# A change to a kernel

A Trainium2 kernel in raw Bass. Each change is traced through the code before it is run; then its result is given, and at the end why.

## The inputs

The reference program's inputs, by name, type and shape:

~~~text
L0_attn_X: float32 [2, 1024, 256]
L0_attn_ln_g: float32 [256]
L0_attn_ln_b: float32 [256]
L0_attn_Wq: float32 [256, 256]
L0_attn_bq: float32 [256]
L0_attn_Wk: float32 [256, 256]
L0_attn_bk: float32 [256]
L0_attn_Wv: float32 [256, 256]
L0_attn_bv: float32 [256]
L0_attn_Wo: float32 [256, 256]
L0_attn_bo: float32 [256]
L0_ffn_U: float32 [8, 256, 64]
L0_ffn_V: float32 [8, 64, 256]
L0_ffn_W1: float32 [256, 256]
L0_ffn_b1: float32 [256]
L0_ffn_W2: float32 [256, 8]
L0_ffn_b2: float32 [8]
~~~

## The kernel

This version passes the check below. Parts that the changes do not touch are left out, as marked.

~~~python
from contextlib import ExitStack
import concourse.bass as bass
from concourse import mybir
ALU = mybir.AluOpType
ACT = mybir.ActivationFunctionType
AX = mybir.AxisListType
F32 = mybir.dt.float32
BF16 = mybir.dt.bfloat16
F32R = mybir.dt.float32r
I32 = mybir.dt.int32
P = 128
HEADS = 16
DH = 16
HPG = 4
VW = 32
CHUNK = 512
TPC = CHUNK // P
LN_EPS = 1e-5
MASKED = -1e30
FLT_MAX = 3.4028235e38
RSQRT_MAGIC = float(0x5F3759DF)
DVE_RING, ACT_RING = 4, 3
STACKS = 4
PROBS = 3
TERMS, PARTS = 6, 3
ROWS = TERMS * DH
RES = 3
def max_units(tiles):
    units = []
    for t in range(tiles):
        for k0 in range(0, (t + 1) * P, CHUNK):
            w = min(CHUNK, (t + 1) * P - k0)
            n = 4 if w == P else 2 if w == 2 * P else 1
            units += [(t, k0, w, tuple(range(j, j + n)), k0 + w == (t + 1) * P) for j in range(0, HPG, n)]
    return units
def on_vector(g, unit):
    return g >= 2 and unit[4] and len(unit[3]) == 1
def block_units(tiles, g, c):
    mine = [u for u, unit in enumerate(max_units(tiles)) if unit[0] // TPC == c]
    if g == c == 0:
        mine.sort(key=lambda u: max_units(tiles)[u][3][-1] >= HPG // 2)
    return mine
def score_steps(tiles):
    return [(c, kt, max(kt * P, c * CHUNK), kt == TPC * (c + 1) - 1)
            for c in range(tiles // TPC) for kt in range(TPC * (c + 1))]
# ... lines 46 to 56 left out
    order, issued, due = [], 0, []
# ... lines 58 to 71 left out
    def target(k):
        for (k0, n0), (k1, n1) in zip(course, course[1:]):
            if k < k1:
                return n0 + (n1 - n0) * (k - k0) / (k1 - k0)
        return len(todo)
    issue_max(course[0][1])
    opening, order = order, []
# ... lines 79 to 99 left out
    for ev in order:
# ... lines 101 to 111 left out
def woven(*lists):
    at = sorted(((i + 0.5) / len(l), n, i) for n, l in enumerate(lists) for i in range(len(l)))
    return [lists[n][i] for _, n, i in at]
def drained_twice(b, rest, g):
    rest = [ev for ev in rest if ev not in (("drain", b, g, 1), ("turn", b, g, 1))]
    drain2, turn2 = ([(kind, b, p) for p in range(2)] for kind in ("drain2", "turn2"))
    return rest + drain2, turn2
def program_order(batches, groups, tiles, parts):
    C = tiles // TPC
    ks, pairs = range(parts), range(0, tiles, 2)
    def chunk_tiles(c):
        return range(c * TPC, (c + 1) * TPC)
    def begin(b, c):
        return ([("xt", b, c, k) for k in ks] + [("qk", b, m, c, w) for m in ks for w in range(2)]
                + [("stack", b, 0, c)])
    def residual(b, c):
        return [("ot", b, c, k) for k in ks] + [
            ("r1", b, t) for t in pairs if t in chunk_tiles(c)] + [("ln2", b, c * TPC, TPC)]
    def mixture(b, c):
        return ([("x1t", b, c, k) for k in ks], [("h", b, c, k) for k in ks] + [("lg", b, c), ("weigh", b, c)])
    def maps(b, c):
        ts = chunk_tiles(c)
        o = [[("vx", b, t)] * (t in ts) + [("avt", b, t - 1)] * (t - 1 in ts) + [("u", b, t - 2)] * (t - 2 in ts)
             for t in range(ts[0], ts[-1] + 3)]
        return [e for part in o for e in part]
    half = len(pairs) // 2
    vs = [[("v", b, t) for t in pairs] for b in range(batches)]
    third = [[("ln3", b, c * TPC, TPC) for c in range(C)] for b in range(batches)]
    order = ([("load", 0)] + [("ln1", 0, c * TPC, TPC) for c in range(C)] + begin(0, 0) + [("stack", 0, 1, 0)]
             + begin(0, 1)[:parts] + vs[0][:2])
    for b in range(batches):
        nb = b + 1
        res = [residual(b, c) for c in range(C)]
        mix = [mixture(b, c) for c in range(C)]
# ... lines 146 to 163 left out
        opening, rest = attention_order(b, groups, tiles, beside)
# ... lines 165 to 168 left out
        else:
            order += qks[:3] + woven(qks[3:-1], before[:5], opening[:5]) + qks[-1:]
            order += woven(before[5:], opening[5:], vs[b][:1]) + third[b - 1][1:] + vs[b][1:]
        if nb == batches:
            rest, turn2 = drained_twice(b, rest, groups - 1)
        order += rest
        turned, mixed = mix[1]
        ot, (r4, r6, n) = res[1][:parts], res[1][parts:]
        if nb < batches:
            first, second = begin(nb, 0), begin(nb, 1)
            before = m[1]
            qk, (here, xt, later) = first[parts:-1], (first[-1:], second[:parts], [("stack", nb, 1, 0)])
            order += qk[:1] + ot + m[0][8:10] + [r4, r6, n] + qk[1:2] + m[0][10:11] + qk[2:3] + [("load", nb)] + turned
            order += qk[3:] + here + later + xt + mixed[:-2] + m[0][11:] + mixed[-2:] + third[b][:1] + [("alpha", b, 1)]
        else:
            ot, x1t, h, lg, weigh, alpha = ([(kind, b, p) for p in range(2)] for kind in ("ot2", "x1t2", "h2", "lg2", "weigh2", "alpha2"))
            norm = [("ln2", b, TPC + 2 * p, 2) for p in range(2)]
            avt2, avt3, u1, u2, u3 = m[0][7], m[0][9], m[0][8], m[0][10], m[0][11]
            order += [*turn2, u1, *ot, r4, avt3, norm[0], r6, x1t[0], norm[1], u2, h[0], x1t[1], lg[0], weigh[0], u3, alpha[0], h[1]]
            order += [*m[1][:1], lg[1], weigh[1], *m[1][1:2], alpha[1]]
            order += third[b][:1] + m[1][2:7] + [("ln3", b, TPC, 1)] + m[1][7:9] + [("ln3", b, TPC + 1, 1)]
            order += m[1][9:] + [("ln3", b, TPC + 2, 2)]
    return order
def block_kernel(nc, x, vecs, rows, wq, wk, wv, wo, w1, w2, vt, ut, out):
    NB, S, D = x.shape
    T = S // P
    C = S // CHUNK
    KC = D // P
    E = w2.shape[1]
    ER = vt.shape[1]
    RC = ER // P
    G = HEADS // HPG
    units, steps = max_units(T), score_steps(T)
    U, ST = len(units), len(steps)
    order = with_parts(program_order(NB, G, T, KC))
# ... lines 204 to 207 left out
    with ExitStack() as ctx:
        def sb(name, shape, dt=F32):
            return ctx.enter_context(nc.sbuf_tensor(name, shape, dt))
        def sem(name):
            return ctx.enter_context(nc.semaphore(name))
# ... lines 213 to 215 left out
        w_1 = sb("w_1", [P, 2, KC, D], F32R)
        w_2 = sb("w_2", [P, KC, E])
        v_t = sb("v_t", [P, 2, KC, ER], F32R)
        u_t = sb("u_t", [P, RC, D])
        cols = sb("cols", [P, 5, KC])
        flat = sb("flat", [P, 2 * D + E])
# ... lines 222 to 226 left out
        x_in = sb("x_in", [P, T, D])
        x1 = sb("x1", [P, T, D])
# ... lines 229 to 245 left out
        rstd = sb("rstd", [P, T])
        shift = sb("shift", [P, T])
        eps = sb("eps", [P, 1])
        root = sb("root", [P, len(quick), 2, TPC])
        lg = sb("lg", [P, C, TPC, E])
        le = sb("le", [P, C, TPC, E])
        sm = sb("sm", [P, C, TPC])
        alpha = sb("alpha", [P, C, TPC, E])
        o_t = h_t = sb("o_t", [P, KC, CHUNK])
        x1_t = sb("x1_t", [P, 2, KC, CHUNK], F32R)
        avx = sb("avx", [P, 2, ER])
        avt = sb("avt", [P, 2, ER])
# ... lines 258 to 262 left out
        xt = pr[2][:].rearrange("p (c k) s -> p c k s", c=C)
        ps = ctx.enter_context(nc.psum_tensor("ps", [P, 8, CHUNK], F32))
# ... lines 265 to 268 left out
        s_w = {n: sem(f"s_w_{n}") for n in ("qk", "v", "o", "1", "2", "vt", "ut")}
# ... lines 270 to 280 left out
        s_log = sem("s_log")
        s_root = sem("s_root")
        s_shift = sem("s_shift")
        s_xh = sem("s_xh")
        s_act_full = sem("s_act_full")
        s_act_free = sem("s_act_free")
        s_dve_full = sem("s_dve_full")
        s_dve_free = sem("s_dve_free")
        s_weight_near = sem("s_weight_near")
        s_weight_far = sem("s_weight_far")
        s_near = sem("s_near")
# ... lines 292 to 300 left out
        s_x1 = sem("s_x1_done")
        s_logits = sem("s_logits")
        s_weighed = sem("s_weighed")
        s_y = sem("s_y")
        s_out = sem("s_out")
        def count(*kinds):
            return {ev: n + 1 for n, ev in enumerate(e for e in order if e[0] in kinds)}
        n_act = count("xt", "v", "score", "rows", "ot", "h", "avt", "ot2", "h2")
        n_dve = count("qk", "fold", "max", "turn", "r1", "lg", "x1t", "vx", "u", "turn2", "lg2", "x1t2")
        n_near, n_halve, n_far = count("x1t", "x1t2"), count("halve"), count("far")
        n_high, n_part = count("qk"), count("part")
        n_weigh = count("weigh", "weigh2")
        n_variance = count("ln1", "r1", "u")
        n_root = {ev: n + 1 for n, ev in enumerate(quick)}
        shared = [ev for ev in quick if ev[1] == NB - 1 and ev[3] == 2]
        n_shift = {ev: n + 1 for n, ev in enumerate(shared)}
        def normalised(kind):
            done = [e for e in order if e[0] == kind]
            return {ev: sum(e[3] for e in done[:n + 1]) for n, ev in enumerate(done)}
        n_ln1, n_ln2, n_ln3 = normalised("ln1"), normalised("ln2"), normalised("ln3")
        n_logits = count("lg", "lg2")
        n_split, n_rows = count("split"), count("rows")
        n_value, n_drain = count("value"), count("drain", "drain2")
        drains = list(n_drain)
        on_diagonal = [s for s, (c, kt, q0, _) in enumerate(steps) if q0 == kt * P]
        n_causal = {ev: n + 1 for n, ev in enumerate(e for e in order if e[0] == "value" and e[3] in on_diagonal)}
        LOADS = 16 * 6
        first_unit, first_of_half = set(), {}
        for g in range(G):
            for c in range(C):
                mine = block_units(T, g, c)
                first_unit.add((g, mine[0]))
                for h in range(2):
                    u = next(u for u in mine if any(j // 2 == h for j in units[u][3]))
                    first_of_half.setdefault((g, u), []).append(h)
        def turn_of(drain):
            return (drain[0].replace("drain", "turn"), *drain[1:])
        def pair(p):
            return slice(2 * p * P, 2 * (p + 1) * P)
        def act_bank(ev):
            return ps[:, DVE_RING + (n_act[ev] - 1) % ACT_RING, :]
        def dve_bank(ev):
            return ps[:, (n_dve[ev] - 1) % DVE_RING, :]
        def probs(b, g, s):
            return pr[(n_value["value", b, g, s] - 1) % PROBS]
        def xh(b, c):
            return early_xh[c] if b else pr[0][:, 2 * c:2 * c + 2].rearrange("p h (t d) -> p (h t) d", d=D)
        def stored(b):
            return sum(ev[1] < b for ev in n_ln3)
        def part(w, c, n):
            return parts(w, c)[:, n]
        def parts(w, c):
            return qk_raw[:, w, c].bitcast(BF16).rearrange("p (n m s) -> p n m s", n=PARTS, m=KC)
        def stack_of(b, g):
            return (b * G + g) % STACKS
        def last_step(c):
            return [s for s in range(ST) if steps[s][0] == c][-1]
        def span(c):
            return slice(c * CHUNK, (c + 1) * CHUNK)
        def tile(t):
            return slice(t * P, (t + 1) * P)
# ... lines 362 to 364 left out
            def weight(dst, src, name):
                sp.dma_start(dst, src.rearrange("(k p) n -> p k n", p=P)).then_inc(s_w[name], 16)
# ... lines 367 to 426 left out
        def _(pool):
# ... lines 428 to 445 left out
            for ev in order:
# ... lines 447 to 459 left out
                if kind == "value" and ev in n_causal:
                    _, _, g, s = ev
                    q0 = steps[s][2]
                    blk = probs(b, g, s)[:, :, q0 % CHUNK:q0 % CHUNK + P]
                    pool.wait_ge(s_act_free, n_act["score", b, g, s, HPG - 1])
                    pool.affine_select(out=blk, in_=blk, compare_op=ALU.is_ge, fill=0.0, base=0,
                                       pattern=[[0, HPG], [1, P]], channel_multiplier=-1).then_inc(s_causal, 1)
        @block.scalar
        def _(act):
            nc.scalar.preload_act_table_set("natural_log_exp_and_others")
            act.wait_ge(s_one_minus, 1)
            def constant_rows(i):
                nc.scalar.activation(stk[i][ROWS:ROWS + PARTS].rearrange("p c h s -> p (c h s)").bitcast(F32),
                                     minus[ROWS:ROWS + PARTS, :].bitcast(F32).to_broadcast([PARTS, C * HPG * CHUNK // 2]),
                                     ACT.Copy).then_inc(s_minus, 1)
            constant_rows(0)
            for ev in order:
                kind, b = ev[:2]
                if ev in n_root:
                    first, second = root[:, n_root[ev] - 1, 0, :ev[3]], root[:, n_root[ev] - 1, 1, :ev[3]]
                    before = {"ln1": ev, "ln2": ("r1", b, ev[2] + ev[3] - 2), "ln3": ("u", b, ev[2] + ev[3] - 1)}[kind]
                    act.wait_ge(s_eps, 1)
                    act.wait_ge(s_variance, n_variance[before])
                    nc.scalar.activation(first, mv[:, ev[2]:ev[2] + ev[3], 1], ACT.Ln, bias=eps[:, 0:1]).then_inc(s_log, 1)
                    act.wait_ge(s_log, n_root[ev])
                    nc.scalar.activation(second, first, ACT.Exp, scale=-0.5).then_inc(s_root, 1)
                    if ev in n_shift:
                        t = ev[2] + 1
                        src, dst, sem_ = (x_in, x1, s_x1) if kind == "ln2" else (x1, y, s_y)
                        act.wait_ge(s_shift, n_shift[ev])
                        nc.scalar.activation(dst[:, t, :], src[:, t, :], ACT.Identity, scale=rstd[:, t:t + 1], bias=shift[:, t:t + 1]).then_inc(sem_, 1)
                    if ev == quick[0]:
                        constant_rows(1)
                        act.wait_ge(s_cols, 16)
                if kind == "v" and b == 0 and ev[2] in (0, 2):
                    constant_rows(2 + ev[2] // 2)
                if kind == "halve":
                    _, _, name, k = ev
                    whole, split = split_weights[name]
                    act.wait_ge(s_w[name], 16)
                    nc.scalar.activation(split[:, 0, k], whole[:, k], ACT.Copy).then_inc(s_weight_near, 1)
                if kind == "x1t":
                    _, _, c, k = ev
                    act.wait_ge(s_dve_full, n_dve[ev])
                    nc.scalar.activation(x1_t[:, 0, k, :], dve_bank(ev), ACT.Copy).then_inc(s_near, 1)
                if kind in ("xt", "ot", "h"):
                    _, _, c, k = ev
                    act.wait_ge(s_act_full, n_act[ev])
                    if kind == "xt":
                        ins = nc.scalar.activation(xt[:, c, k, :], act_bank(ev), ACT.Identity,
# ... lines 510 to 547 left out
                if kind == "drain":
# ... lines 549 to 551 left out
                    if n > 2:
                        act.wait_ge(s_dve_full, n_dve[turn_of(drains[n - 3])])
                    nc.scalar.activation(av_raw[:, n % 2, :], values_bank, ACT.Copy).then_inc(s_drain, 1)
                if kind == "drain2":
                    p = ev[2]
                    act.wait_ge(s_value, n_value["value", b, G - 1, ST - 1])
                    n = n_drain[ev]
                    act.wait_ge(s_dve_full, n_dve[turn_of(drains[n - 3])])
                    nc.scalar.activation(av_raw[:, n % 2, pair(p)], values_bank[:, pair(p)], ACT.Copy).then_inc(s_drain, 1)
                if kind == "ot2":
                    p = ev[2]
                    act.wait_ge(s_act_full, n_act[ev])
                    nc.scalar.activation(o_t[:, :, pair(p)], act_bank(ev).rearrange("p (k s) -> p k s", k=KC), ACT.Copy).then_inc(s_act_free, 1)
                if kind == "x1t2":
                    p = ev[2]
                    act.wait_ge(s_dve_full, n_dve[ev])
                    nc.scalar.activation(x1_t[:, 0, :, pair(p)], dve_bank(ev).rearrange("p (k s) -> p k s", k=KC), ACT.Copy).then_inc(s_near, 1)
                if kind == "h2":
                    p = ev[2]
                    act.wait_ge(s_act_full, n_act[ev])
                    for k in range(KC):
                        ins = nc.scalar.activation(h_t[:, k, pair(p)], act_bank(ev)[:, k * 2 * P:(k + 1) * 2 * P], ACT.Relu, bias=cols[:, 4, k:k + 1])
                    ins.then_inc(s_act_free, 1)
                if kind == "weigh2":
                    p = ev[2]
                    act.wait_ge(s_logits, n_logits["lg2", b, p])
                    nc.scalar.activation(le[:, 1, 2 * p:2 * p + 2], lg[:, 1, 2 * p:2 * p + 2], ACT.Exp).then_inc(s_weighed, 1)
                if kind == "weigh":
                    c = ev[2]
                    act.wait_ge(s_logits, n_logits["lg", b, c])
                    nc.scalar.activation(le[:, c], lg[:, c], ACT.Exp).then_inc(s_weighed, 1)
                if kind == "avt":
                    t = ev[2]
                    act.wait_ge(s_act_full, n_act[ev])
                    if t >= 2:
                        act.wait_ge(s_dve_full, n_dve["u", b, t - 2])
                    nc.scalar.activation(avt[:, t % 2, :], act_bank(ev), ACT.Copy).then_inc(s_act_free, 1)
        @block.vector
        def _(dve):
            done = [0]
            def link(ins):
                done[0] += 1
                ins.then_inc(s_dve, 1)
                dve.wait_ge(s_dve, done[0])
            def refine_rstd(ts, ev):
                first = root[:, n_root[ev] - 1, 1, :len(ts)]
                v, t, i = (nv[:, n, :len(ts)] for n in range(3))
                span_ = slice(ts[0], ts[-1] + 1)
                link(nc.vector.tensor_scalar(v, mv[:, span_, 1], LN_EPS, None, ALU.add))
                dve.wait_ge(s_root, n_root[ev])
                link(nc.vector.tensor_tensor(t, first, first, ALU.mult))
                link(nc.vector.scalar_tensor_tensor(i, t, -0.5, v, ALU.mult, ALU.mult))
                link(nc.vector.scalar_tensor_tensor(rstd[:, span_], i, 1.5, first, ALU.add, ALU.mult))
            def make_rstd(ts):
                v, i, yy, t = (nv[:, n, :len(ts)] for n in range(4))
                span_ = slice(ts[0], ts[-1] + 1)
                link(nc.vector.tensor_scalar(v, mv[:, span_, 1], LN_EPS, None, ALU.add))
                link(nc.vector.tensor_scalar(i.bitcast(I32), v.bitcast(I32), 1, None, ALU.logical_shift_right))
                link(nc.vector.tensor_scalar(yy.bitcast(I32), i.bitcast(I32), -1.0, RSQRT_MAGIC, ALU.mult, ALU.add))
                for step in range(3):
                    link(nc.vector.tensor_tensor(t, yy, yy, ALU.mult))
                    link(nc.vector.scalar_tensor_tensor(i, t, -0.5, v, ALU.mult, ALU.mult))
                    dst = rstd[:, span_] if step == 2 else yy
                    link(nc.vector.scalar_tensor_tensor(dst, i, 1.5, yy, ALU.add, ALU.mult))
            def statistics(ts, src, ev):
                for t in ts:
                    if kind == "ln1" and b == 0 and t % 2 == 0:
                        dve.wait_ge(s_x[t // 2], 16)
                    ins = nc.vector.bn_stats(st6[:, t, :], src[:, t - ts[0], :])
                link(ins)
                for t in ts:
                    ins = nc.vector.bn_aggr(mv[:, t, :], st6[:, t, :])
                ins.then_inc(s_variance, 1)
                dve.wait_ge(s_variance, n_variance[ev])
            def normalise(ts, dst, src, sem_, ev):
                if ev in n_root:
                    refine_rstd(ts, ev)
                else:
                    make_rstd(ts)
                if ev in n_shift:
                    t = ts[-1]
                    nc.vector.scalar_tensor_tensor(shift[:, t:t + 1], mv[:, t, 0:1], -1.0, rstd[:, t:t + 1], ALU.mult, ALU.mult).then_inc(s_shift, 1)
                for t in ts[:1] if ev in n_shift else ts:
                    nc.vector.tensor_scalar(dst[:, t - ts[0], :], src[:, t - ts[0], :], mv[:, t, 0:1], rstd[:, t:t + 1],
                                            ALU.subtract, ALU.mult).then_inc(sem_, 1)
            for ev in order:
# ... lines 638 to 699 left out
                if kind == "turn":
# ... lines 701 to 706 left out
                    nc.vector.tensor_tensor(
                        o_sb[:, c * TPC:(c + 1) * TPC, g * HPG * DH:(g + 1) * HPG * DH].rearrange(
                            "p t (h d) -> p t h d", h=HPG),
                        o4[:, :, :, 0:DH], rs[:].unsqueeze(3).to_broadcast([P, TPC, HPG, DH]),
                        ALU.mult).then_inc(s_dve_free, 1)
                if kind == "turn2":
                    p = ev[2]
                    dve.wait_ge(s_dve_full, n_dve[ev])
                    o4 = dve_bank(ev)[:, 0:2 * P].rearrange("p (t h v) -> p t h v", t=2, h=HPG)
                    inverse = rs[:, 2 * p:2 * p + 2]
                    link(nc.vector.reciprocal(inverse, o4[:, :, :, DH]))
                    nc.vector.tensor_tensor(
                        o_sb[:, TPC + 2 * p:TPC + 2 * p + 2, (G - 1) * HPG * DH:].rearrange("p t (h d) -> p t h d", h=HPG),
                        o4[:, :, :, 0:DH], inverse.unsqueeze(3).to_broadcast([P, 2, HPG, DH]), ALU.mult).then_inc(s_dve_free, 1)
                if kind == "x1t2":
                    p = ev[2]
                    dve.wait_ge(s_near, n_near[ev])
                    nc.vector.tensor_tensor(x1_t[:, 1, :, pair(p)], dve_bank(ev).rearrange("p (k s) -> p k s", k=KC),
                                            x1_t[:, 0, :, pair(p)].bitcast(F32), ALU.subtract).then_inc(s_dve_free, 1)
                if kind == "lg2":
                    p = ev[2]
                    mine, largest = lg[:, 1, 2 * p:2 * p + 2], sm[:, 1, 2 * p:2 * p + 2]
                    dve.wait_ge(s_dve_full, n_dve[ev])
                    nc.vector.tensor_tensor(mine, dve_bank(ev)[:, 0:2 * E].rearrange("p (t e) -> p t e", t=2),
                                            flat[:, 2 * D:].unsqueeze(1).to_broadcast([P, 2, E]), ALU.add).then_inc(s_dve_free, 1)
                    dve.wait_ge(s_dve_free, n_dve[ev])
                    link(nc.vector.tensor_reduce(largest, mine, AX.X, ALU.max))
                    nc.vector.tensor_tensor(mine, mine, largest.unsqueeze(2).to_broadcast([P, 2, E]), ALU.subtract).then_inc(s_logits, 1)
                if kind == "alpha2":
                    p = ev[2]
                    mine, total = le[:, 1, 2 * p:2 * p + 2], sm[:, 1, 2 * p:2 * p + 2]
                    dve.wait_ge(s_weighed, n_weigh["weigh2", b, p])
                    link(nc.vector.tensor_reduce(total, mine, AX.X, ALU.add))
                    link(nc.vector.reciprocal(total, total))
                    link(nc.vector.tensor_tensor(alpha[:, 1, 2 * p:2 * p + 2], mine, total.unsqueeze(2).to_broadcast([P, 2, E]), ALU.mult))
                if kind == "r1":
                    t = ev[2]
                    dve.wait_ge(s_dve_full, n_dve[ev])
                    dve.wait_ge(s_bo, b * T + t + 2)
                    nc.vector.tensor_tensor(x_in[:, t:t + 2, :], dve_bank(ev).rearrange("p (t d) -> p t d", t=2),
                                            x_in[:, t:t + 2, :], ALU.add).then_inc(s_dve_free, 1)
                    dve.wait_ge(s_dve_free, n_dve[ev])
                    statistics((t, t + 1), x_in[:, t:t + 2], ev)
                if kind == "ln2":
                    normalise(range(ev[2], ev[2] + ev[3]), x1[:, ev[2]:ev[2] + ev[3]], x_in[:, ev[2]:ev[2] + ev[3]], s_x1, ev)
                if kind == "lg":
                    c = ev[2]
                    dve.wait_ge(s_dve_full, n_dve[ev])
                    b2 = flat[:, 2 * D:].unsqueeze(1).to_broadcast([P, TPC, E])
                    nc.vector.tensor_tensor(lg[:, c], dve_bank(ev)[:, 0:TPC * E].rearrange("p (t e) -> p t e", t=TPC), b2,
# ... lines 757 to 768 left out
                if kind == "vx":
                    t = ev[2]
                    dve.wait_ge(s_dve_full, n_dve[ev])
                    if t >= 2:
                        dve.wait_ge(s_act_full, n_act["avt", b, t - 2])
                    nc.vector.tensor_tensor(
                        avx[:, t % 2, :].rearrange("p (e r) -> p e r", e=E),
                        dve_bank(ev).rearrange("p (e r) -> p e r", e=E),
                        alpha[:, t // TPC, t % TPC, :].unsqueeze(2).to_broadcast([P, E, ER // E]),
                        ALU.mult).then_inc(s_dve_free, 1)
                if kind == "u":
                    t = ev[2]
                    dve.wait_ge(s_dve_full, n_dve[ev])
                    nc.vector.tensor_tensor(x1[:, t, :], dve_bank(ev)[:, 0:D], x1[:, t, :], ALU.add).then_inc(s_dve_free, 1)
                    dve.wait_ge(s_dve_free, n_dve[ev])
                    statistics((t,), x1[:, t:t + 1], ev)
                if kind == "ln3":
                    normalise(range(ev[2], ev[2] + ev[3]), y[:, ev[2]:ev[2] + ev[3]], x1[:, ev[2]:ev[2] + ev[3]], s_y, ev)
        @block.tensor
        def _(pe):
            def take_act(ev):
                if n_act[ev] > ACT_RING:
                    pe.wait_ge(s_act_free, n_act[ev] - ACT_RING)
                return act_bank(ev)
            def take_dve(ev):
                if n_dve[ev] > DVE_RING:
                    pe.wait_ge(s_dve_free, n_dve[ev] - DVE_RING)
                return dve_bank(ev)
            def weights(name, b, n=16):
                if b == 0:
                    pe.wait_ge(s_w[name], n)
            def turn(bank, src, k, sem_=None, done=0):
                for i in range(TPC):
                    if sem_ is not None:
                        pe.wait_ge(sem_, done - TPC + 1 + i)
                    last = nc.tensor.transpose(bank[:, tile(i)], src[:, i, tile(k)], ident[:])
                return last
            def product(out_, lhs, rhs, n, copied=None):
                for k in range(n):
                    if copied:
                        pe.wait_ge(s_act_free, n_act[copied(k)])
                    last = nc.tensor.matmul(out_, lhs(k), rhs(k), start=(k == 0), stop=(k == n - 1))
                return last
            def part_products(out_, lhs, rhs, which, n, start=False, stop=False):
                terms = [(i, j, k) for i, j in which for k in range(n)]
                for i, j, k in terms:
                    last = nc.tensor.matmul(out_, lhs(i, k), rhs(j, k), start=start and (i, j, k) == terms[0],
                                            stop=stop and (i, j, k) == terms[-1])
                return last
            def turn_over(bank, n):
                for _ in range(n):
                    nc.tensor.matmul(bank, ident_b[:], ident_b[:].unsqueeze(1).to_broadcast([P, TPC, P]),
                                     start=True, stop=True)
# ... lines 822 to 824 left out
            for ev in order:
# ... lines 826 to 831 left out
                        by_tile = s_xh, n_ln1["ln1", b, c * TPC, TPC]
# ... lines 833 to 837 left out
                        by_tile = s_x1, n_ln2["ln2", b, c * TPC, TPC]
                        src = x1[:, c * TPC:(c + 1) * TPC]
                    turn(bank, src, k, *(by_tile if k == 0 else ())).then_inc(s_dve_full if kind == "x1t" else s_act_full, 1)
# ... lines 841 to 882 left out
                if kind == "score":
# ... lines 884 to 892 left out
                    nc.tensor.matmul(bank[:, q0 - c * CHUNK:], stk[stack_of(b, g)][0:ROWS + PARTS, kt // TPC, j, tile(kt % TPC)],
                                     stq[stack_of(b, g)][0:ROWS + PARTS, c, j, q0 - c * CHUNK:],
                                     start=True, stop=True).then_inc(s_act_full, 1)
                if kind == "value":
                    _, _, g, s = ev
# ... lines 898 to 900 left out
                    else:
                        pe.wait_ge(s_act_free, n_act["score", b, g, s, HPG - 1])
                    if n_value[ev] == 1:
                        pe.wait_ge(s_ones, 1)
                    if g == 0:
                        pe.wait_ge(s_act_free, n_act["v", b, kt // 2 * 2])
                    if kt == 0:
                        n = n_drain.get(("drain", b, g, c)) or n_drain["drain2", b, 0]
                        if n > 1:
                            pe.wait_ge(s_drain, n - 1)
                    for j in range(HPG):
                        last = nc.tensor.matmul(values_bank[j * VW:(j + 1) * VW, q0 - c * CHUNK:],
                                                va_rows[:, kt, (g * HPG + j) * (DH + 1):(g * HPG + j) * (DH + 1) + VW], probs(b, g, s)[:, j, q0 - c * CHUNK:],
                                                start=(kt == 0), stop=ends)
                    last.then_inc(s_value, 1)
                if kind == "turn":
                    _, _, g, c = ev
# ... lines 918 to 920 left out
                    for i in range(TPC):
                        last = nc.tensor.transpose(bank[:, tile(i)], av_raw[:, n % 2, tile(i)], ident[:])
                    last.then_inc(s_dve_full, 1)
                if kind == "turn2":
                    p = ev[2]
# ... lines 926 to 928 left out
                    for i in range(2):
                        last = nc.tensor.transpose(bank[:, tile(i)], av_raw[:, n % 2, tile(2 * p + i)], ident[:])
                    last.then_inc(s_dve_full, 1)
                if kind in ("ot2", "x1t2"):
                    p = ev[2]
                    bank = take_act(ev) if kind == "ot2" else take_dve(ev)
                    if kind == "ot2":
                        pe.wait_ge(s_dve_free, n_dve["turn2", b, p])
                    else:
                        pe.wait_ge(s_x1, n_ln2["ln2", b, TPC + 2 * p, 2])
                    for k in range(KC):
                        for i in range(2):
                            last = nc.tensor.transpose(bank[:, tile(2 * k + i)], x1[:, TPC + 2 * p + i, tile(k)], ident[:])
                    last.then_inc(s_act_full if kind == "ot2" else s_dve_full, 1)
                if kind == "h2":
                    p = ev[2]
                    bank = take_act(ev)
                    pe.wait_ge(s_near, n_near["x1t2", b, p])
                    pe.wait_ge(s_dve_free, n_dve["x1t2", b, p])
                    for m in range(KC):
                        last = part_products(bank[:, m * 2 * P:(m + 1) * 2 * P], lambda i, k: w_1[:, i, k, tile(m)],
                                             lambda j, k: x1_t[:, j, k, pair(p)], ((0, 0), (1, 0), (0, 1)), KC, start=True, stop=True)
                    last.then_inc(s_act_full, 1)
                if kind == "lg2":
                    p = ev[2]
                    bank = take_dve(ev)
                    pe.wait_ge(s_act_free, n_act["h2", b, p])
                    for i in range(2):
                        last = product(bank[:, i * E:(i + 1) * E], lambda k: h_t[:, k, tile(2 * p + i)], lambda k: w_2[:, k, :], KC)
                    last.then_inc(s_dve_full, 1)
                if kind == "r1":
                    t = ev[2]
                    bank = take_dve(ev)
                    weights("o", b)
                    for i in range(2):
                        last = product(bank[:, i * D:(i + 1) * D], lambda k: o_t[:, k, tile((t + i) % TPC)], lambda k: w_o[:, k, :], KC,
                                       lambda k: ("ot2", b, t % TPC // 2) if ("ot2", b, 0) in n_act and t >= TPC else ("ot", b, t // TPC, k))
                    last.then_inc(s_dve_full, 1)
                if kind == "h":
                    _, _, c, m = ev
                    bank = take_act(ev)
                    if b == 0:
                        pe.wait_ge(s_weight_far, n_far["far", 0, "1", KC - 1])
                    sides = lambda i, k: w_1[:, i, k, tile(m)], lambda j, k: x1_t[:, j, k, :]
                    pe.wait_ge(s_near, n_near["x1t", b, c, KC - 1])
                    part_products(bank, *sides, ((0, 0), (1, 0)), KC, start=True)
                    pe.wait_ge(s_dve_free, n_dve["x1t", b, c, KC - 1])
                    part_products(bank, *sides, ((0, 1),), KC, stop=True).then_inc(s_act_full, 1)
                if kind == "lg":
                    c = ev[2]
                    bank = take_dve(ev)
                    weights("2", b)
                    pe.wait_ge(s_act_free, n_act["h", b, c, KC - 1])
                    for i in range(TPC):
                        last = product(bank[:, i * E:(i + 1) * E], lambda k: h_t[:, k, tile(i)],
                                       lambda k: w_2[:, k, :], KC)
                    last.then_inc(s_dve_full, 1)
                if kind == "vx":
                    t = ev[2]
# ... lines 988 to 1005 left out
def kernel(**inputs):
# ... lines 1007 to 1011 left out
    D = x.shape[-1]
    n = D // P
    def by_pairs(v):
        return v.reshape(-1, HEADS // HPG, 2, n, DH).transpose(0, 3, 1, 2, 4).reshape(v.shape)
    def by_partition(v):
        return v.reshape(n, P).T
    vecs = np.concatenate([by_partition(v) for v in (
        a["L0_attn_ln_g"], a["L0_attn_ln_b"], by_pairs(a["L0_attn_bq"]), by_pairs(a["L0_attn_bk"]), a["L0_ffn_b1"])], axis=1)
    rows = np.concatenate([a["L0_attn_bv"], a["L0_attn_bo"], a["L0_ffn_b2"]])
    ins = {
        "x": x, "vecs": vecs, "rows": rows,
        "wq": by_pairs(a["L0_attn_Wq"]), "wk": by_pairs(a["L0_attn_Wk"]), "wv": a["L0_attn_Wv"], "wo": a["L0_attn_Wo"],
        "w1": a["L0_ffn_W1"], "w2": a["L0_ffn_W2"],
        "vt": a["L0_ffn_V"].transpose(2, 0, 1).reshape(D, -1),
        "ut": a["L0_ffn_U"].transpose(0, 2, 1).reshape(-1, D),
# ... lines 1027 to 1029 left out
    for name, v in ins.items():
        v = np.ascontiguousarray(v)
        arrays[f"in_{name}"] = v
        args.append(nc.dram_tensor(f"in_{name}", v.shape, mybir.dt.from_np(v.dtype), kind="ExternalInput").ap())
    out = nc.dram_tensor("out_y", x.shape, mybir.dt.from_np(x.dtype), kind="ExternalOutput").ap()
# ... lines 1035 to 1038 left out
~~~

## The check

Each version is built for the chip and then run in the instruction-level simulator with its race detector on. The run must end, and the outputs must be finite and agree with the reference within bounds. A version can fail by a data race, a semaphore race, a deadlock, NaN or inf, wrong values, a read of memory that it has not written, or a refusal by the build. The simulator fills memory that was never written with NaN and refuses most reads of bytes that still belong to an earlier tile.

## Change 1, to the kernel above

~~~diff
--- before.py
+++ after.py
@@ -112,10 +112,6 @@
 def woven(*lists):
     at = sorted(((i + 0.5) / len(l), n, i) for n, l in enumerate(lists) for i in range(len(l)))
     return [lists[n][i] for _, n, i in at]
-def drained_twice(b, rest, g):
-    rest = [ev for ev in rest if ev not in (("drain", b, g, 1), ("turn", b, g, 1))]
-    drain2, turn2 = ([(kind, b, p) for p in range(2)] for kind in ("drain2", "turn2"))
-    return rest + drain2, turn2
 def program_order(batches, groups, tiles, parts):
     C = tiles // TPC
     ks, pairs = range(parts), range(0, tiles, 2)
@@ -169,10 +165,13 @@
         else:
             order += qks[:3] + woven(qks[3:-1], before[:5], opening[:5]) + qks[-1:]
             order += woven(before[5:], opening[5:], vs[b][:1]) + third[b - 1][1:] + vs[b][1:]
+        turned, mixed = mix[1]
         if nb == batches:
-            rest, turn2 = drained_twice(b, rest, groups - 1)
+            drain2, turn2 = ([(kind, b, p) for p in range(2)] for kind in ("drain2", "turn2"))
+            whole = ("drain", b, groups - 1, 1), ("turn", b, groups - 1, 1)
+            mixed = mix[1][1]
+            rest = [ev for ev in rest if ev not in whole] + drain2
         order += rest
-        turned, mixed = mix[1]
         ot, (r4, r6, n) = res[1][:parts], res[1][parts:]
         if nb < batches:
             first, second = begin(nb, 0), begin(nb, 1)
@@ -181,12 +180,12 @@
             order += qk[:1] + ot + m[0][8:10] + [r4, r6, n] + qk[1:2] + m[0][10:11] + qk[2:3] + [("load", nb)] + turned
             order += qk[3:] + here + later + xt + mixed[:-2] + m[0][11:] + mixed[-2:] + third[b][:1] + [("alpha", b, 1)]
         else:
-            ot, x1t, h, lg, weigh, alpha = ([(kind, b, p) for p in range(2)] for kind in ("ot2", "x1t2", "h2", "lg2", "weigh2", "alpha2"))
+            ot, x1t = ([(kind, b, p) for p in range(2)] for kind in ("ot2", "x1t2"))
             norm = [("ln2", b, TPC + 2 * p, 2) for p in range(2)]
-            avt2, avt3, u1, u2, u3 = m[0][7], m[0][9], m[0][8], m[0][10], m[0][11]
-            order += [*turn2, u1, *ot, r4, avt3, norm[0], r6, x1t[0], norm[1], u2, h[0], x1t[1], lg[0], weigh[0], u3, alpha[0], h[1]]
-            order += [*m[1][:1], lg[1], weigh[1], *m[1][1:2], alpha[1]]
-            order += third[b][:1] + m[1][2:7] + [("ln3", b, TPC, 1)] + m[1][7:9] + [("ln3", b, TPC + 1, 1)]
+            h, (lg, weigh), vx = mixed[:parts], mixed[parts:], m[1][:2]
+            order += turn2 + ot + [r4, r6] + norm + m[0][8:11] + x1t + m[0][11:] + [("stat", b, t) for t in chunk_tiles(0)]
+            order += third[b][:1] + h + vx[:1] + [lg, weigh, ("alpha", b, 1)] + vx[1:]
+            order += m[1][2:7] + [("ln3", b, TPC, 1)] + m[1][7:9] + [("ln3", b, TPC + 1, 1)]
             order += m[1][9:] + [("ln3", b, TPC + 2, 2)]
     return order
 def block_kernel(nc, x, vecs, rows, wq, wk, wv, wo, w1, w2, vt, ut, out):
@@ -305,12 +304,14 @@
         s_out = sem("s_out")
         def count(*kinds):
             return {ev: n + 1 for n, ev in enumerate(e for e in order if e[0] in kinds)}
-        n_act = count("xt", "v", "score", "rows", "ot", "h", "avt", "ot2", "h2")
-        n_dve = count("qk", "fold", "max", "turn", "r1", "lg", "x1t", "vx", "u", "turn2", "lg2", "x1t2")
+        n_act = count("xt", "v", "score", "rows", "ot", "h", "avt", "ot2")
+        n_dve = count("qk", "fold", "max", "turn", "r1", "lg", "x1t", "vx", "u", "turn2", "x1t2")
         n_near, n_halve, n_far = count("x1t", "x1t2"), count("halve"), count("far")
         n_high, n_part = count("qk"), count("part")
-        n_weigh = count("weigh", "weigh2")
-        n_variance = count("ln1", "r1", "u")
+        n_weigh = count("weigh")
+        later = {ev[1:] for ev in order if ev[0] == "stat"}
+        n_variance = {ev: n + 1 for n, ev in enumerate(
+            ev for ev in order if ev[0] in ("ln1", "r1", "stat") or ev[0] == "u" and ev[1:] not in later)}
         n_root = {ev: n + 1 for n, ev in enumerate(quick)}
         shared = [ev for ev in quick if ev[1] == NB - 1 and ev[3] == 2]
         n_shift = {ev: n + 1 for n, ev in enumerate(shared)}
@@ -318,7 +319,7 @@
             done = [e for e in order if e[0] == kind]
             return {ev: sum(e[3] for e in done[:n + 1]) for n, ev in enumerate(done)}
         n_ln1, n_ln2, n_ln3 = normalised("ln1"), normalised("ln2"), normalised("ln3")
-        n_logits = count("lg", "lg2")
+        n_logits = count("lg")
         n_split, n_rows = count("split"), count("rows")
         n_value, n_drain = count("value"), count("drain", "drain2")
         drains = list(n_drain)
@@ -335,6 +336,8 @@
                     first_of_half.setdefault((g, u), []).append(h)
         def turn_of(drain):
             return (drain[0].replace("drain", "turn"), *drain[1:])
+        def last_x1t(b, c):
+            return ("x1t2", b, 1) if ("x1t2", b, 1) in n_near and c else ("x1t", b, c, KC - 1)
         def pair(p):
             return slice(2 * p * P, 2 * (p + 1) * P)
         def act_bank(ev):
@@ -477,7 +480,7 @@
                 kind, b = ev[:2]
                 if ev in n_root:
                     first, second = root[:, n_root[ev] - 1, 0, :ev[3]], root[:, n_root[ev] - 1, 1, :ev[3]]
-                    before = {"ln1": ev, "ln2": ("r1", b, ev[2] + ev[3] - 2), "ln3": ("u", b, ev[2] + ev[3] - 1)}[kind]
+                    before = {"ln1": ev, "ln2": ("r1", b, ev[2] + ev[3] - 2), "ln3": ("stat" if (b, ev[2]) in later else "u", b, ev[2] + ev[3] - 1)}[kind]
                     act.wait_ge(s_eps, 1)
                     act.wait_ge(s_variance, n_variance[before])
                     nc.scalar.activation(first, mv[:, ev[2]:ev[2] + ev[3], 1], ACT.Ln, bias=eps[:, 0:1]).then_inc(s_log, 1)
@@ -566,16 +569,6 @@
                     p = ev[2]
                     act.wait_ge(s_dve_full, n_dve[ev])
                     nc.scalar.activation(x1_t[:, 0, :, pair(p)], dve_bank(ev).rearrange("p (k s) -> p k s", k=KC), ACT.Copy).then_inc(s_near, 1)
-                if kind == "h2":
-                    p = ev[2]
-                    act.wait_ge(s_act_full, n_act[ev])
-                    for k in range(KC):
-                        ins = nc.scalar.activation(h_t[:, k, pair(p)], act_bank(ev)[:, k * 2 * P:(k + 1) * 2 * P], ACT.Relu, bias=cols[:, 4, k:k + 1])
-                    ins.then_inc(s_act_free, 1)
-                if kind == "weigh2":
-                    p = ev[2]
-                    act.wait_ge(s_logits, n_logits["lg2", b, p])
-                    nc.scalar.activation(le[:, 1, 2 * p:2 * p + 2], lg[:, 1, 2 * p:2 * p + 2], ACT.Exp).then_inc(s_weighed, 1)
                 if kind == "weigh":
                     c = ev[2]
                     act.wait_ge(s_logits, n_logits["lg", b, c])
@@ -723,22 +716,10 @@
                     dve.wait_ge(s_near, n_near[ev])
                     nc.vector.tensor_tensor(x1_t[:, 1, :, pair(p)], dve_bank(ev).rearrange("p (k s) -> p k s", k=KC),
                                             x1_t[:, 0, :, pair(p)].bitcast(F32), ALU.subtract).then_inc(s_dve_free, 1)
-                if kind == "lg2":
-                    p = ev[2]
-                    mine, largest = lg[:, 1, 2 * p:2 * p + 2], sm[:, 1, 2 * p:2 * p + 2]
-                    dve.wait_ge(s_dve_full, n_dve[ev])
-                    nc.vector.tensor_tensor(mine, dve_bank(ev)[:, 0:2 * E].rearrange("p (t e) -> p t e", t=2),
-                                            flat[:, 2 * D:].unsqueeze(1).to_broadcast([P, 2, E]), ALU.add).then_inc(s_dve_free, 1)
-                    dve.wait_ge(s_dve_free, n_dve[ev])
-                    link(nc.vector.tensor_reduce(largest, mine, AX.X, ALU.max))
-                    nc.vector.tensor_tensor(mine, mine, largest.unsqueeze(2).to_broadcast([P, 2, E]), ALU.subtract).then_inc(s_logits, 1)
-                if kind == "alpha2":
-                    p = ev[2]
-                    mine, total = le[:, 1, 2 * p:2 * p + 2], sm[:, 1, 2 * p:2 * p + 2]
-                    dve.wait_ge(s_weighed, n_weigh["weigh2", b, p])
-                    link(nc.vector.tensor_reduce(total, mine, AX.X, ALU.add))
-                    link(nc.vector.reciprocal(total, total))
-                    link(nc.vector.tensor_tensor(alpha[:, 1, 2 * p:2 * p + 2], mine, total.unsqueeze(2).to_broadcast([P, 2, E]), ALU.mult))
+                if kind == "stat":
+                    t = ev[2]
+                    dve.wait_ge(s_dve_free, n_dve["u", b, t])
+                    statistics((t,), x1[:, t:t + 1], ev)
                 if kind == "r1":
                     t = ev[2]
                     dve.wait_ge(s_dve_full, n_dve[ev])
@@ -780,8 +761,9 @@
                     t = ev[2]
                     dve.wait_ge(s_dve_full, n_dve[ev])
                     nc.vector.tensor_tensor(x1[:, t, :], dve_bank(ev)[:, 0:D], x1[:, t, :], ALU.add).then_inc(s_dve_free, 1)
-                    dve.wait_ge(s_dve_free, n_dve[ev])
-                    statistics((t,), x1[:, t:t + 1], ev)
+                    if ev in n_variance:
+                        dve.wait_ge(s_dve_free, n_dve[ev])
+                        statistics((t,), x1[:, t:t + 1], ev)
                 if kind == "ln3":
                     normalise(range(ev[2], ev[2] + ev[3]), y[:, ev[2]:ev[2] + ev[3]], x1[:, ev[2]:ev[2] + ev[3]], s_y, ev)
         @block.tensor
@@ -905,7 +887,7 @@
                     if g == 0:
                         pe.wait_ge(s_act_free, n_act["v", b, kt // 2 * 2])
                     if kt == 0:
-                        n = n_drain.get(("drain", b, g, c)) or n_drain["drain2", b, 0]
+                        n = n_drain[("drain", b, g, c) if ("drain", b, g, c) in n_drain else ("drain2", b, 0)]
                         if n > 1:
                             pe.wait_ge(s_drain, n - 1)
                     for j in range(HPG):
@@ -934,28 +916,12 @@
                     bank = take_act(ev) if kind == "ot2" else take_dve(ev)
                     if kind == "ot2":
                         pe.wait_ge(s_dve_free, n_dve["turn2", b, p])
-                    else:
-                        pe.wait_ge(s_x1, n_ln2["ln2", b, TPC + 2 * p, 2])
                     for k in range(KC):
                         for i in range(2):
+                            if kind == "x1t2" and k == 0:
+                                pe.wait_ge(s_x1, n_ln2["ln2", b, TPC + 2 * p, 2] - 1 + i)
                             last = nc.tensor.transpose(bank[:, tile(2 * k + i)], x1[:, TPC + 2 * p + i, tile(k)], ident[:])
                     last.then_inc(s_act_full if kind == "ot2" else s_dve_full, 1)
-                if kind == "h2":
-                    p = ev[2]
-                    bank = take_act(ev)
-                    pe.wait_ge(s_near, n_near["x1t2", b, p])
-                    pe.wait_ge(s_dve_free, n_dve["x1t2", b, p])
-                    for m in range(KC):
-                        last = part_products(bank[:, m * 2 * P:(m + 1) * 2 * P], lambda i, k: w_1[:, i, k, tile(m)],
-                                             lambda j, k: x1_t[:, j, k, pair(p)], ((0, 0), (1, 0), (0, 1)), KC, start=True, stop=True)
-                    last.then_inc(s_act_full, 1)
-                if kind == "lg2":
-                    p = ev[2]
-                    bank = take_dve(ev)
-                    pe.wait_ge(s_act_free, n_act["h2", b, p])
-                    for i in range(2):
-                        last = product(bank[:, i * E:(i + 1) * E], lambda k: h_t[:, k, tile(2 * p + i)], lambda k: w_2[:, k, :], KC)
-                    last.then_inc(s_dve_full, 1)
                 if kind == "r1":
                     t = ev[2]
                     bank = take_dve(ev)
@@ -970,9 +936,9 @@
                     if b == 0:
                         pe.wait_ge(s_weight_far, n_far["far", 0, "1", KC - 1])
                     sides = lambda i, k: w_1[:, i, k, tile(m)], lambda j, k: x1_t[:, j, k, :]
-                    pe.wait_ge(s_near, n_near["x1t", b, c, KC - 1])
+                    pe.wait_ge(s_near, n_near[last_x1t(b, c)])
                     part_products(bank, *sides, ((0, 0), (1, 0)), KC, start=True)
-                    pe.wait_ge(s_dve_free, n_dve["x1t", b, c, KC - 1])
+                    pe.wait_ge(s_dve_free, n_dve[last_x1t(b, c)])
                     part_products(bank, *sides, ((0, 1),), KC, stop=True).then_inc(s_act_full, 1)
                 if kind == "lg":
                     c = ev[2]
~~~

### Trace

1. Hunks in diff order.
 - `drained_twice` goes; the last batch builds `drain2` and `turn2` inline.
 - The tail order is rewritten: `norm` adjacent, `x1t` as a pair, new `stat` events, whole `h`, `lg`, `weigh`, `alpha` for chunk 1, and `vx[:1]` ahead of `lg`.
 - `n_act`, `n_dve`, `n_weigh`, `n_logits` lose the "2" kinds; `n_variance` swaps `u` for `stat` where listed in `later`.
 - `last_x1t` is added.
 - ACT: `before` for `ln3` picks `stat` or `u`; `h2` and `weigh2` go.
 - DVE: `lg2` and `alpha2` go, `stat` comes, and `u` computes statistics only if counted.
 - PE: the `n_drain` lookup is respelled. `x1t2` waits on `s_x1` per tile. `h2` and `lg2` go, and `h` waits through `last_x1t`.

2. Indices of `m[0]`. `maps(b, 0)` runs t=0..5 and gives vx0, vx1, avt0, vx2, avt1, u0, vx3, avt2, u1, avt3, u2, u3 (0 to 11). So `m[0][8:11]` is u1, avt3, u2 and `m[0][11:]` is u3. Whether 0 to 7 are placed earlier is in left-out lines of `program_order`, but the old tail used 7 only as an unused name, so the coverage is unchanged. For chunk 1, `m[1][:2]` is vx4, vx5 and `m[1][2:7]` starts at avt4. Each event appears once.

3. Does `stat` count correctly? `later` holds (b,0)..(b,3) of the last batch. `u` of those tiles is not in `n_variance`, so its handler skips statistics. `stat` t waits `s_dve_free` for u t, then `bn_stats`, `link`, `bn_aggr`, one increment of `s_variance`. One increment per counted event, in DVE order. ACT for `ln3` (b,0,4), if it is in `quick`, waits for `("stat", b, 3)`, which exists; for tiles 4 to 7 it takes `u`. This holds together.

4. `h` of chunk 1. `last_x1t(b, 1)` gives `("x1t2", b, 1)` in the last batch and `("x1t", b, 1, KC-1)` before. `n_near` counts both kinds, `n_dve` has `x1t2`, and both halves of `x1_t` are written in event order by ACT and DVE. `h` writes `h_t`, which is `o_t`; PE issues r4 and r6 before `h`, and matmuls complete in program order, so the ACT wait on `s_act_full` covers those reads. `lg` waits `n_act["h", b, 1, KC-1]`. Closed.

5. Deadlock among rings? PE: turn2 ×2, ot ×2, r4, r6, u1, avt3, u2, x1t2 ×2, u3. With four DVE banks, x1t2 0 waits for the release of the bank of r4, which DVE gives before `norm`. DVE then needs `s_root`, which ACT gives after r4's statistics. No cycle appears in the printed lines.

6. The per-tile wait in `x1t2`. The line is `pe.wait_ge(s_x1, n_ln2["ln2", b, TPC + 2 * p, 2] - 1 + i)`. Let N be the count before `norm[0]`. Then `n_ln2` is N+2 for `norm[0]` and N+4 for `norm[1]`. PE waits N+1 before transposing tile 4 and N+2 before tile 5. Who increments? Is it DVE alone, as for whole-chunk `x1t`?

7. `n_shift` holds events of `quick` of the last batch with `ev[3] == 2`. The definition of `quick` is left out, but the ACT line `(x_in, x1, s_x1) if kind == "ln2"` serves `ln2` events in `n_shift`, and the only `ln2` events of size 2 are those of `norm`. For these, DVE runs `for t in ts[:1] if ev in n_shift else ts`, which increments `s_x1` once, for tile 4. ACT writes tile 5 with `ACT.Identity` and increments `s_x1` once.

8. Are the two increments ordered? DVE issues the `shift` instruction with `then_inc(s_shift, 1)` and only then the `tensor_scalar` of tile 4. ACT needs just `act.wait_ge(s_shift, n_shift[ev])`; nothing makes it wait for the `tensor_scalar`. The Trainium skill's overview says engines run in parallel and synchronise only through semaphores. So either increment may be the one that takes `s_x1` to N+1. If ACT comes first, PE passes N+1 and transposes `x1[:, 4, ...]` while DVE is still to write it. The wait N+1 can be met by different increments, with no other wait on tile 4. The old code waited for N+2, both increments, before any transpose.

9. The same holds for p=1: N+3 comes from DVE tile 6 or ACT tile 7. Could N+2 be met by DVE tiles 4 and 6 without ACT tile 5, now that `norm` is adjacent? DVE's `refine_rstd` for `norm[1]` waits for the root of `norm[1]`, which ACT issues after tile 5's activation on its FIFO queue. Whether that covers tile 5's increment is left as a doubt, but step 8 does not need it.

10. The order of `vx[:1]`. The tail reads `h + vx[:1] + [lg, weigh, ("alpha", b, 1)] + vx[1:]`. On DVE the vx4 handler multiplies by `alpha[:, t // TPC, t % TPC, :]`, that is `alpha[:, 1, 0, :]`, with no wait on alpha. In the old order `alpha[0]` came before `m[1][:1]`. Now, does any other line write the last batch's `alpha[:, 1]` before vx4? `alpha2` is removed, and the only `("alpha", b, 1)` of the last batch stands after vx4. `with_parts` is partly left out; on the printed order, vx4 reads the previous batch's alpha for chunk 1, or unwritten bytes if there is only one batch. `avx` for tile 4 would then be finite and wrong, and output tile 4 with it. This is a second fault, later than step 8.

11. The `n_drain` lookup: counts start at 1, so `or` and the membership test agree. The removed `h2`, `lg2`, `weigh2`, `alpha2` leave no waits in the printed lines that name them.

12. Weighing. Two faults stand. The `s_x1` wait at N+1 has two unordered increments from ACT and DVE; the race detector is expected to meet it at `x1t2`, before any comparison of outputs. The stale alpha for tile 4 would give wrong values at the end if the run were let through. The forecast is a semaphore race on `s_x1`, with wrong values as the second possibility and a data race on `x1` tile 4 as another report of the first fault.

Verdict before the run: it fails with a semaphore race (chance of passing: 3 in 100).

### Result

The version failed with a semaphore race.

~~~text
SemaphoreRace: PE (I-6607) waits for semaphore $160 s_x1_done >= 13, which can be met by DVE (I-3315) (incremented it to 13) and also by Activation (I-1820) (incremented it to 14): on hardware the wait may pass after either.
~~~

## Trying a fix

Step 8 found it: with N = 12, PE I-6607 waits for `s_x1_done` >= 13 in `x1t2`, which DVE I-3315 (13) or Activation I-1820 (14) can meet. Both increments must be awaited. Step 10's `vx[:1]` ahead of `alpha` is mended too.

~~~diff
--- before.py
+++ after.py
@@ -185,5 +185,5 @@
             h, (lg, weigh), vx = mixed[:parts], mixed[parts:], m[1][:2]
             order += turn2 + ot + [r4, r6] + norm + m[0][8:11] + x1t + m[0][11:] + [("stat", b, t) for t in chunk_tiles(0)]
-            order += third[b][:1] + h + vx[:1] + [lg, weigh, ("alpha", b, 1)] + vx[1:]
+            order += third[b][:1] + h + [lg, weigh, ("alpha", b, 1)] + vx
             order += m[1][2:7] + [("ln3", b, TPC, 1)] + m[1][7:9] + [("ln3", b, TPC + 1, 1)]
             order += m[1][9:] + [("ln3", b, TPC + 2, 2)]
@@ -917,8 +917,8 @@
                     if kind == "ot2":
                         pe.wait_ge(s_dve_free, n_dve["turn2", b, p])
+                    else:
+                        pe.wait_ge(s_x1, n_ln2["ln2", b, TPC + 2 * p, 2])
                     for k in range(KC):
                         for i in range(2):
-                            if kind == "x1t2" and k == 0:
-                                pe.wait_ge(s_x1, n_ln2["ln2", b, TPC + 2 * p, 2] - 1 + i)
                             last = nc.tensor.transpose(bank[:, tile(2 * k + i)], x1[:, TPC + 2 * p + i, tile(k)], ident[:])
                     last.then_inc(s_act_full if kind == "ot2" else s_dve_full, 1)
~~~

Each wait now counts both increments of its pair. With `norm` adjacent, the next pair's DVE increment must follow tile 5's on ACT; it does through `s_root`, if `norm[1]` is in `quick`, which is likely but left out. `vx` after `alpha` reads this batch's weights, and every engine follows the same new order, so no ring cycle appears. The left-out `alpha` handler and `with_parts` remain a moderate risk. Chance of passing: 82 in 100.

The patched version passed the check.

The run confirms that the patched order and waits pass together, not on a chip, where it was not run. The patch cures the fault: the wait again counts DVE's and ACT's increments. It gives up the per-tile wait, so tile 4's transposes wait for tile 5 too, and `vx[:1]` ahead of `lg`. Neither hunk was tested alone. That `norm[1]` is in `quick` remains a guess at a left-out line.

## Why change 1 failed

The rule is that an increment which a wait does not count, but which could meet it in place of one that it counts, must be ordered after the wait, or after the increments that the wait counts. The wait for N+1 counts DVE's increment for tile 4, and ACT's increment for tile 5 is ordered after neither. A wait for N+2 counts both, so their order does not matter. Before the change PE waited for both before any transpose, and `norm[1]` stood after `x1t[0]`.

The rule for `alpha` comes from the code: the `vx` handler on DVE has no wait on `alpha`, so only the order of events supplies this batch's values. Before the change `alpha[0]` stood ahead of `m[1][:1]`.

A chip could be harmed by the first fault (not run): PE could transpose tile 4 before DVE writes it, since the overview page of the Trainium skill has the engines synchronise only through semaphores.

The trace in hindsight. The forecast of a semaphore race on `s_x1` was right. Step 8 decided it, on the counts set up in step 6. Step 1 overstates one hunk: `n_act` keeps `ot2` and `n_dve` keeps `turn2` and `x1t2`, as step 4 uses. Step 2 rests partly on left-out lines for `m[0]` 0 to 7, and step 7 on the unprinted `quick`; the message's Activation increment bears out step 7 for `norm[0]`. Step 10's one-batch alternative is ruled out: the count of 12 before `norm[0]` is 8 from an earlier batch and 4 from chunk 0. Its second fault, vx4 reading `alpha[:, 1, 0, :]` before `("alpha", b, 1)`, was reported by no run; the patched version removes it by order. Step 9's doubt about N+2 was not borne out: the patched version keeps `norm` adjacent and waits for N+2, and the check passed.

To carry over. When a wait on a shared semaphore is lowered from the full count to a per-tile value, list every engine that increments it and check that each increment left out of the new count is ordered after the wait, or after the increments that the wait counts.
